# A change to a kernel

A Trainium2 kernel in Tile for eight cores. Each change is traced through the code before it is run; then its result is given, and at the end why.

## The inputs

From the reference program:

~~~python
kernel_name = 'mk_macaron_d1_jaxref_r8_7b21a2'
_drawn_inputs = setup_float32
def setup_float32(seed: int=0):
    np.random.seed(seed)
    _w = jnp.asarray
    def _L0_attn_setup():
        import jax, jax.numpy as jnp
        import numpy as np
        HIDDEN = 256
        N_HEADS = 16
        N_KV_HEADS = 4
        HEAD_DIM = 128
        THETA = 10000.0
        MASK_NEG = -2.3819763e+38
        def apply_rotary_emb(x, theta=THETA):
            B, S, H, D = x.shape
            half = D // 2
            freqs = 1.0 / theta ** (jnp.arange(0, D, 2, dtype=jnp.float32) / D)
            ang = jnp.arange(S, dtype=jnp.float32)[:, None] * freqs[None, :]
            cos = jnp.cos(ang)[None, :, None, :]
            sin = jnp.sin(ang)[None, :, None, :]
            xf = x.astype(jnp.float32)
            x1, x2 = (xf[..., :half], xf[..., half:])
            real = x1 * cos - x2 * sin
            imag = x1 * sin + x2 * cos
            return jnp.concatenate([real, imag], axis=-1).astype(x.dtype)
        key = jax.random.key(0)
        k1, k2, k3 = jax.random.split(key, 3)
        B, S = (2, 256)
        lim_qkv = 1.0 / np.sqrt(HIDDEN)
        lim_o = 1.0 / np.sqrt(N_HEADS * HEAD_DIM)
        x = jax.random.normal(k1, (B, S, HIDDEN), dtype=jnp.float32)
        Wqkv = jax.random.uniform(k2, (HIDDEN, (N_HEADS + 2 * N_KV_HEADS) * HEAD_DIM), minval=-lim_qkv, maxval=lim_qkv, dtype=jnp.float32)
        Wo = jax.random.uniform(k3, (N_HEADS * HEAD_DIM, HIDDEN), minval=-lim_o, maxval=lim_o, dtype=jnp.float32)
        return {'x': x, 'Wqkv': Wqkv, 'Wo': Wo}
    _L0_attn_in = _L0_attn_setup()
    def _L0_ffn_setup():
        import jax, jax.numpy as jnp
        import numpy as np
        B, T, D, F, E, K = (2, 128, 256, 96, 16, 2)
        key = jax.random.key(0)
        k0, k1, k2, k3, k4 = jax.random.split(key, 5)
        scale = 0.02
        return {'x': jax.random.normal(k0, (B, T, D), dtype=jnp.float32), 'router_w': jax.random.normal(k1, (D, E), dtype=jnp.float32) * scale, 'gate_w': jax.random.normal(k2, (E, D, F), dtype=jnp.float32) * scale, 'up_w': jax.random.normal(k3, (E, D, F), dtype=jnp.float32) * scale, 'down_w': jax.random.normal(k4, (E, F, D), dtype=jnp.float32) * scale}
    _L0_ffn_in = _L0_ffn_setup()
    _d = {'L0_attn_x': _L0_attn_in['x'], 'L0_attn_Wqkv': _L0_attn_in['Wqkv'], 'L0_attn_Wo': _L0_attn_in['Wo'], 'L0_ffn_router_w': _L0_ffn_in['router_w'], 'L0_ffn_gate_w': _L0_ffn_in['gate_w'], 'L0_ffn_up_w': _L0_ffn_in['up_w'], 'L0_ffn_down_w': _L0_ffn_in['down_w']}
    _x0 = _d['L0_attn_x']
    _d['L0_attn_x'] = jax.random.normal(jax.random.fold_in(jax.random.key(0), 1), (4, 512, 256), dtype=_x0.dtype)
    del _x0
    return _d
def setup_float32(seed=0):
    import zlib
    import numpy as np
    out = dict(_drawn_inputs(seed))
    spreads = {}
    factors = {'L0_ffn_router_w': 8.0,
     'L0_ffn_gate_w': 7.789,
     'L0_ffn_up_w': 7.719,
     'L0_ffn_down_w': 7.69}
    for name, (base, spread) in spreads.items():
        noise = np.random.default_rng([zlib.crc32(name.encode()), seed]).standard_normal(out[name].shape)
        drawn = base * np.exp(spread * noise) if base else spread * noise
        out[name] = jnp.asarray(drawn.astype(out[name].dtype))
    for name, factor in factors.items():
        out[name] = (out[name] * factor).astype(out[name].dtype)
    return out
def setup_inputs():
    return {k: jnp.asarray(v).astype(jnp.bfloat16) for k, v in setup_float32(0).items()}
~~~

## The kernel

This version passes the check below.

~~~python
import numpy as np
import ml_dtypes
from concourse import mybir, bass
from concourse.libnrt import PhysicalAddress
import concourse.replica_groups as rg
dt = mybir.dt
A = mybir.ActivationFunctionType
OP = mybir.AluOpType
F32, F16, BF = dt.float32, dt.float16, dt.bfloat16
PSUM = bass.MemoryType.PSUM
ENG = mybir.EngineType
def input_shard_spec():
    return {"L0_attn_x": (("core_a", "core_b"), None, None)}
def _tables():
    half = 64
    fr = 1.0 / 10000.0 ** (np.arange(0, 128, 2, dtype=np.float64) / 128)
    cs = np.zeros((2, 128, 2, 256), np.float32)
    bias = np.zeros((2, 128, 2), np.float32)
    for h in range(2):
        pos = np.concatenate([h * 128 + np.arange(128), (3 - h) * 128 + np.arange(128)])
        ang = (pos[None, :].astype(np.float32) * fr[:, None].astype(np.float32)).astype(np.float64)
        c, s = np.cos(ang), np.sin(ang)
        cs[h, :half, 0] = c
        cs[h, half:, 0] = c
        cs[h, :half, 1] = -s
        cs[h, half:, 1] = s
        bias[h, :, 0] = 0.0 if h == 1 else -1e30
        bias[h, :, 1] = 0.0 if h == 0 else -1e30
    sel = np.zeros((16, 4, 128), np.float32)
    for j in range(4):
        for p in range(128):
            e = 4 * j + p // 32
            sel[e, j, p] = 0.25
    perm = np.zeros((128, 128), np.float32)
    for d in range(128):
        perm[(d + 64) % 128, d] = 1.0
    return (cs.astype(ml_dtypes.bfloat16), bias, sel.astype(np.float16), np.eye(128, dtype=np.float16),
            perm.astype(ml_dtypes.bfloat16))
def kernel(tc, ins, outs):
    nc = tc.nc
    x = ins["L0_attn_x"]
    wqkv_d, wo_d = ins["L0_attn_Wqkv"], ins["L0_attn_Wo"]
    rw_d, gw_d, uw_d, dw_d = (ins["L0_ffn_" + n] for n in ("router_w", "gate_w", "up_w", "down_w"))
    out = outs[0]
    cs_n, bias_n, sel_n, id_n, perm_n = _tables()
    cs_d = nc.inline_tensor(cs_n, name="rope_cs")
    bias_d = nc.inline_tensor(bias_n, name="part_bias")
    sel_d = nc.inline_tensor(sel_n, name="sel_tab")
    perm_d = nc.inline_tensor(perm_n, name="perm_tab")
    id_d = nc.inline_tensor(id_n, name="ident_tab")
    from contextlib import ExitStack
    with ExitStack() as es:
        cst = es.enter_context(tc.tile_pool(name="cst", bufs=1))
        sm = es.enter_context(tc.tile_pool(name="sm", bufs=4))
        wk = es.enter_context(tc.tile_pool(name="wk", bufs=3))
        ps = es.enter_context(tc.tile_pool(name="ps", bufs=8, space=PSUM))
        gw = cst.tile([128, 2, 1536], BF, name="gw")
        uw = cst.tile([128, 2, 1536], BF, name="uw")
        def load_gu(eng, w, wd, j, k):
            eng.dma_start(out=w[:, k, j * 384:(j + 1) * 384].rearrange("d (e f) -> d e f", e=4),
                          in_=wd[4 * j:4 * j + 4, k * 128:(k + 1) * 128, :].rearrange("e d f -> d e f"))
        wz = cst.tile([128, 512], BF, name="wz")
        nc.vector.memset(wz[:], 0.0)
        hv = nc.vector.partition_id() % 2
        gat = [cst.tile([128, 8, 256], BF, name="gat%d" % t) for t in range(2)]
        for t in range(2):
            nc.vector.memset(gat[t][:], 0.0)
        xb4 = cst.tile([128, 4, 256], BF, name="xb4")
        xsrc = x[0].rearrange("(a p) d -> p a d", p=128)
        nc.sync.dma_start(out=xb4[:, 0:2], in_=xsrc[:, 0:2])
        nc.scalar.dma_start(out=xb4[:, 2:4], in_=xsrc[:, 2:4])
        ident = cst.tile([128, 128], F16, name="ident")
        nc.scalar.dma_start(out=ident[:], in_=id_d[:])
        load_gu(nc.sync, gw, gw_d, 0, 0)
        load_gu(nc.scalar, gw, gw_d, 0, 1)
        load_gu(nc.sync, uw, uw_d, 0, 0)
        load_gu(nc.sync, uw, uw_d, 0, 1)
        rw = cst.tile([128, 2, 16], BF, name="rw")
        nc.sync.dma_start(out=rw[:], in_=rw_d.rearrange("(k p) e -> p k e", p=128))
        for j in range(1, 4):
            for (w, wd) in ((gw, gw_d), (uw, uw_d)):
                for k in range(2):
                    load_gu(nc.sync, w, wd, j, k)
            if j == 1:
                sel = cst.tile([16, 4, 128], F16, name="sel")
                nc.sync.dma_start(out=sel[:], in_=sel_d[:])
        hh = nc.sync.partition_id() % 2
        dw = cst.tile([128, 12, 256], BF, name="dw")
        nc.sync.dma_start(out=dw[:].rearrange("p (j c) d -> p j c d", c=3),
                          in_=dw_d.rearrange("e f d -> (e f) d").rearrange("(j p c) d -> p j c d", j=4, c=3))
        wqkv = cst.tile([128, 2, 3072], BF, name="wqkv")
        wsrc = wqkv_d.rearrange("(k p) f -> p k f", p=128)
        nc.sync.dma_start(out=wqkv[:, :, 2048:3072], in_=wsrc[:, :, 2048:3072])
        nc.sync.dma_start(out=wqkv[:, :, 0:1024], in_=wsrc[:, :, 0:1024])
        perm = cst.tile([128, 128], BF, name="perm")
        nc.sync.dma_start(out=perm[:], in_=perm_d[:])
        cs = cst.tile([128, 2, 256], BF, name="cs")
        nc.sync.dma_start(out=cs[:], in_=cs_d[bass.ds(hh, 1)].rearrange("o p a t -> (o p) a t"))
        pb = cst.tile([128, 2], F32, name="pb")
        nc.sync.dma_start(out=pb[:], in_=bias_d[bass.ds(hh, 1)].rearrange("o p a -> (o p) a"))
        nc.sync.dma_start(out=wqkv[:, :, 1024:2048], in_=wsrc[:, :, 1024:2048])
        wo = cst.tile([128, 16, 256], BF, name="wo")
        nc.sync.dma_start(out=wo[:], in_=wo_d.rearrange("(h p) d -> p h d", p=128))
        nhalf = cst.tile([128, 1], F32, name="nhalf")
        nc.gpsimd.memset(nhalf[:], -0.5)
        dmy = cst.tile([128, 1], F32, name="dmy")
        nc.scalar.activation(dmy[:], nhalf[:, 0:1], A.Silu)
        kv = cst.tile([128, 2056], BF, name="kv")
        kvp = cst.tile([128, 2056], BF, name="kvp")
        kT = kv[:, 0:1024].rearrange("p (g t) -> p g t", g=4)
        vA = kv[:, 1024:2056].rearrange("p (t g d) -> p t g d", t=2, g=4)
        kTp = kvp[:, 0:1024].rearrange("p (g t) -> p g t", g=4)
        vAp = kvp[:, 1024:2056].rearrange("p (t g d) -> p t g d", t=2, g=4)
        for t in range(2):
            nc.gpsimd.memset(vA[:, t, :, 128:129], 1.0)
        def mm(shape=(128, 512), d=F32, name="mm"):
            return ps.tile(list(shape), d, name=name, tag="mm")
        def tsl(t):
            return slice(t * 128, (t + 1) * 128)
        xs = [xb4[:, bass.ds(hv, 1)].rearrange("p o d -> p (o d)"),
              xb4[:, bass.ds(3 - hv, 1)].rearrange("p o d -> p (o d)")]
        class Ln:
            def __init__(self, xin, add=None):
                self.x, self.add = xin, add
            def s0(self):
                nc.vector.tensor_tensor(self.x, self.add[0], self.add[1], op=OP.add)
            def s1(self):
                self.st = sm.tile([128, 6], F32, name="st")
                nc.vector.bn_stats(self.st[:], self.x)
            def s2(self):
                self.mv = sm.tile([128, 2], F32, name="mv")
                nc.vector.bn_aggr(self.mv[:], self.st[:])
            def s3(self):
                ve = sm.tile([128, 1], F32, name="ve")
                nc.vector.tensor_scalar(ve[:], self.mv[:, 1:2], 1e-5, None, OP.add)
                self.rs = sm.tile([128, 1], F32, name="rs")
                nc.gpsimd.tensor_tensor(self.rs[:], ve[:], nhalf[:], op=OP.pow)
            def s4(self):
                self.xm = wk.tile([128, 256], F32, name="xm")
                nc.vector.tensor_scalar(self.xm[:], self.x, self.mv[:, 0:1], None, OP.subtract)
            def a(self):
                if self.add:
                    self.s0()
                self.s1(); self.s2(); self.s3(); self.s4()
                return self
            def b(self):
                self.hi = wk.tile([128, 256], F16, name="hi")
                nc.vector.tensor_scalar(self.hi[:], self.xm[:], self.rs[:], None, OP.mult)
                return self
            def c(self):
                self.lo = wk.tile([128, 256], F16, name="lo")
                nc.vector.scalar_tensor_tensor(self.lo[:], self.xm[:], self.rs[:], self.hi[:], OP.mult, OP.subtract)
                return self
        def tpose(src, xT, t, cp):
            tp = mm(shape=(128, 2, 128), d=F16, name="tp")
            for k in range(2):
                nc.tensor.transpose(tp[:, k], src[:, k * 128:(k + 1) * 128], ident[:])
            cp(xT[:, :, tsl(t)], tp[:])
        class Moe:
            def __init__(self, nm):
                self.xT = cst.tile([128, 2, 256], F16, name="xT" + nm)
                self.lT = cst.tile([128, 2, 256], F16, name="lT" + nm)
                self.cT = cst.tile([16, 256], F16, name="cT" + nm)
                self.cb = [cst.tile([128, 4, 128], F16, name="cb%d%s" % (t, nm)) for t in range(2)]
                self.hs = {(t, j): cst.tile([128, 3, 128], F16, name="h%d%d%s" % (t, j, nm))
                           for t in range(2) for j in range(4)}
                self.ln, self.gu, self.su, self.ch = {}, {}, {}, {}
            def t_hi(self, t):
                tpose(self.ln[t].hi, self.xT, t, nc.vector.tensor_copy)
            def t_lo(self, t, cp):
                tpose(self.ln[t].lo, self.lT, t, cp)
            def router(self, tl):
                n = len(tl)
                lg = mm(shape=(128, n, 16), name="lg")
                for q, t in enumerate(tl):
                    i = 0
                    for src in (self.xT, self.lT):
                        for k in range(2):
                            nc.tensor.matmul(lg[:, q], src[:, k, tsl(t)], rw[:, k], start=i == 0, stop=i == 3)
                            i += 1
                m8 = sm.tile([128, n, 8], F32, name="m8_%d" % n)
                for q in range(n):
                    nc.vector.max(m8[:, q], lg[:, q])
                ss = sm.tile([128, n, 1], F32, name="ss%d" % n)
                nc.vector.tensor_tensor(ss[:], m8[:, :, 0:1], m8[:, :, 1:2], op=OP.add)
                z = sm.tile([128, n, 16], F32, name="z%d" % n)
                nc.vector.scalar_tensor_tensor(z[:], lg[:], 2.0, ss[:].broadcast_to([128, n, 16]), OP.mult, OP.subtract)
                th = sm.tile([128, n, 16], F32, name="th%d" % n)
                nc.scalar.activation(th[:], z[:], A.Tanh, scale=0.5)
                mk = sm.tile([128, n, 16], F32, name="mk%d" % n)
                nc.vector.tensor_tensor(mk[:], lg[:], m8[:, :, 1:2].broadcast_to([128, n, 16]), op=OP.is_ge)
                ch = sm.tile([128, n, 16], F16, name="ch%d" % n)
                nc.vector.scalar_tensor_tensor(ch[:], th[:], 1.0, mk[:], OP.add, OP.mult)
                for q, t in enumerate(tl):
                    self.ch[t] = ch[:, q]
            def ctr(self, tl):
                n = len(tl)
                ct = mm(shape=(16, n, 128), d=F16, name="ct")
                for q, t in enumerate(tl):
                    nc.tensor.transpose(ct[:, q], self.ch[t], ident[:])
                nc.vector.tensor_copy(self.cT[:, tl[0] * 128:(tl[-1] + 1) * 128], ct[:].rearrange("p t q -> p (t q)"))
            def cbm(self, t, cp):
                c = mm(shape=(128, 4, 128), name="cp")
                for j in range(4):
                    nc.tensor.matmul(c[:, j], sel[:, j], self.cT[:, tsl(t)], start=True, stop=True)
                cp(self.cb[t][:], c[:])
            def gum(self, t, j):
                gp, up = mm(shape=(128, 3, 128), name="gp"), mm(shape=(128, 3, 128), name="up")
                self.gu[t, j] = (gp, up)
                for (acc, w) in ((gp, gw), (up, uw)):
                    for c in range(3):
                        for k in range(2):
                            nc.tensor.matmul(acc[:, c], w[:, k, j * 384 + c:j * 384 + c + 382:3],
                                             self.xT[:, k, tsl(t)], start=k == 0, stop=k == 1)
            def act(self, t, j):
                gp, up = self.gu[t, j]
                s = wk.tile([128, 3, 128], F32, name="s")
                nc.scalar.activation(s[:], gp[:], A.Silu)
                su = wk.tile([128, 3, 128], F16, name="su", bufs=8)
                nc.vector.tensor_tensor(su[:], s[:], up[:], op=OP.mult)
                self.su[t, j] = su
            def hm(self, t, j, eng=None):
                (eng or nc.vector).tensor_tensor(self.hs[t, j][:], self.su[t, j][:],
                                                 self.cb[t][:, j:j + 1].broadcast_to([128, 3, 128]), op=OP.mult)
            def down(self, t, y, js):
                for j in js:
                    for c in range(3):
                        nc.tensor.matmul(y[:], self.hs[t, j][:, c], dw[:, 3 * j + c],
                                         start=(j == 0 and c == 0), stop=(j == 3 and c == 2))
        def ytile(t):
            return mm(shape=(128, 256), name="y%d" % t)
        es.enter_context(tc.manual_schedule(engines={ENG.PE, ENG.DVE, ENG.Activation}))
        vcopy, acopy = nc.vector.tensor_copy, nc.scalar.copy
        x1 = cst.tile([128, 2, 256], F32, name="x1")
        aT = cst.tile([128, 2, 256], F16, name="aT")
        m = Moe("a")
        for n in (512,) * 7 + (256,) * 3:
            wps = mm(name="warm")
            nc.tensor.matmul(wps[:, 0:n], wz[:, 0:128], wz[:, 0:n], start=True, stop=True)
        l0, l1 = m.ln[0], m.ln[1] = Ln(xs[0]), Ln(xs[1])
        l0.a(); l1.s1(); l1.s2(); l1.s3(); l0.b()
        m.t_hi(0)
        l1.s4(); l1.b()
        m.t_hi(1)
        l0.c(); l1.c()
        m.gum(0, 0); m.act(0, 0)
        for t in range(2):
            m.t_lo(t, acopy)
        m.router([0, 1])
        m.gum(1, 0); m.act(1, 0)
        m.gum(0, 1); m.act(0, 1)
        m.ctr([0, 1])
        m.gum(1, 1); m.act(1, 1)
        m.cbm(0, acopy); m.cbm(1, acopy)
        m.gum(0, 2); m.act(0, 2)
        for j in range(2):
            m.hm(0, j)
        m.gum(0, 3); m.act(0, 3)
        m.hm(0, 2)
        m.gum(1, 2); m.act(1, 2)
        m.hm(0, 3)
        m.gum(1, 3); m.act(1, 3)
        nc.scalar.activation(dmy[:], m.su[1, 3][:, 0, 0:1], A.Exp, scale=0.0)
        y = ytile(0)
        m.down(0, y, range(4))
        la = [Ln(x1[:, 0], (y[:], xs[0])), None]
        m.hm(1, 0); m.hm(1, 1)
        la[0].s0(); m.hm(1, 2); la[0].s1(); m.hm(1, 3); la[0].s2(); la[0].s3(); la[0].s4()
        y = ytile(1)
        m.down(1, y, range(4))
        la[1] = Ln(x1[:, 1], (y[:], xs[1]))
        la[0].b()
        la[1].s0(); la[1].s1()
        groups = [list(range(8))]
        def target(base, r):
            return PhysicalAddress.from_phys(rg.logical_to_physical_core_id(base + r))
        kraw = cst.tile([128, 4, 256], BF, name="kraw")
        raw = [cst.tile([128, 16, 128], BF, name="raw%d" % t) for t in range(2)]
        rot = [cst.tile([128, 16, 128], BF, name="rot%d" % t) for t in range(2)]
        qT = [cst.tile([128, 16, 128], BF, name="qT%d" % t) for t in range(2)]
        qc = {}
        def Kp(t):
            kp = mm(shape=(128, 4, 128), name="kp")
            for g in range(4):
                for k in range(2):
                    c0 = 2048 + g * 128
                    nc.tensor.matmul(kp[:, g], wqkv[:, k, c0:c0 + 128], aT[:, k, tsl(t)], start=k == 0, stop=k == 1)
            nc.scalar.copy(kraw[:, :, tsl(t)], kp[:])
        def Vp(t):
            vp = mm(shape=(128, 4, 128), name="vp")
            for k in range(2):
                nc.tensor.matmul(vp[:], aT[:, k, tsl(t)], wqkv[:, k, 2560:3072], start=k == 0, stop=k == 1)
            nc.scalar.copy(vA[:, t, :, 0:128], vp[:])
        rps = {}
        def Kr(t):
            rps[t] = mm(shape=(128, 4, 128), name="rp")
            nc.tensor.matmul(rps[t][:], perm[:], kraw[:, :, tsl(t)], start=True, stop=True)
        def Kf(t):
            kc = wk.tile([128, 4, 128], BF, name="kc")
            ks = wk.tile([128, 4, 128], BF, name="ks")
            nc.vector.tensor_tensor(kc[:], kraw[:, :, tsl(t)], cs[:, 0:1, tsl(t)].broadcast_to([128, 4, 128]), op=OP.mult)
            nc.vector.tensor_tensor(ks[:], rps[t][:], cs[:, 1:2, tsl(t)].broadcast_to([128, 4, 128]), op=OP.mult)
            nc.vector.tensor_tensor(kT[:, :, tsl(t)], kc[:], ks[:], op=OP.add)
        def Qp(t, g):
            qp = mm(shape=(128, 4, 128), name="qp")
            for a in range(4):
                for k in range(2):
                    c0 = g * 512 + a * 128
                    nc.tensor.matmul(qp[:, a], wqkv[:, k, c0:c0 + 128], aT[:, k, tsl(t)], start=k == 0, stop=k == 1)
            nc.scalar.copy(raw[t][:, 4 * g:4 * g + 4], qp[:])
            if g % 2 == 1:
                hs = slice(8 * (g // 2), 8 * (g // 2) + 8)
                nc.sync.dma_start(out=rot[t][0:64, hs], in_=raw[t][64:128, hs])
                nc.sync.dma_start(out=rot[t][64:128, hs], in_=raw[t][0:64, hs])
        def Qc(t, f, eng=None):
            hs = slice(8 * f, 8 * f + 8)
            qc[t, f] = wk.tile([128, 8, 128], BF, name="qc", bufs=4)
            (eng or nc.vector).tensor_tensor(qc[t, f][:], raw[t][:, hs], cs[:, 0:1, tsl(t)].broadcast_to([128, 8, 128]), op=OP.mult)
        def Qf(t, f):
            hs = slice(8 * f, 8 * f + 8)
            qs = wk.tile([128, 8, 128], BF, name="qs")
            nc.vector.tensor_tensor(qs[:], rot[t][:, hs], cs[:, 1:2, tsl(t)].broadcast_to([128, 8, 128]), op=OP.mult)
            nc.vector.tensor_tensor(qT[t][:, hs], qc[t, f][:], qs[:], op=OP.add)
        tpose(la[0].hi, aT, 0, vcopy)
        Kp(0); Vp(0)
        la[1].s2(); la[1].s3(); la[1].s4(); la[1].b()
        Qp(0, 0)
        Kr(0)
        Qp(0, 1)
        Qc(0, 0, nc.gpsimd)
        Kf(0)
        Qp(0, 2)
        tpose(la[1].hi, aT, 1, vcopy)
        Qp(0, 3)
        Qc(0, 1, nc.gpsimd)
        Kp(1); Vp(1)
        Qp(1, 0)
        Kr(1)
        Qf(0, 0)
        Kf(1)
        Qp(1, 1)
        Qf(0, 1)
        Qp(1, 2); Qp(1, 3)
        Qc(1, 0); Qc(1, 1)
        atT = [cst.tile([128, 16, 128], BF, name="atT%d" % t) for t in range(2)]
        SC = 128.0 ** -0.5
        with tc.collective(replica_groups=groups, shared_outs=[kvp[:], gat[0][:], gat[1][:]], sems=3) as cc:
            for arm in tc.SwitchCoreId([ENG.Pool], n=128):
                me = arm.logical % 8
                d = target(arm.logical - me, me ^ 1)
                cc.remote_dma(out_ap=kvp[:], in_ap=kv[:], pid=d.pnc, routing_id=d.rid,
                              dma_engine_mask=rg.get_dma_mask_from_physical(arm.pa.phys, d.phys),
                              remote_sem=cc.sems[0])
            cc.wait_inc(cc.sems[0], 16, acquire=[kvp[:]])
            BL = [(kT, vA, 0, 0, True, None), (kT, vA, 0, 1, False, None), (kT, vA, 1, 1, True, None),
                  (kTp, vAp, 0, 0, False, 0), (kTp, vAp, 0, 1, False, None), (kTp, vAp, 1, 1, False, 1)]
            pts, ans = {}, {}
            def S(g, n):
                kk, vv, bi, t, diag, bcol = BL[n]
                sp = mm(shape=(128, 4, 128), name="sp")
                nc.tensor.matmul(sp[:], kk[:, g, tsl(bi)], qT[t][:, 4 * g:4 * g + 4], start=True, stop=True)
                pt = wk.tile([128, 4, 128], BF, name="pt", bufs=16)
                if bcol is None:
                    nc.scalar.activation(pt[:], sp[:], A.Exp, scale=SC)
                else:
                    nc.scalar.activation(pt[:], sp[:], A.Exp, scale=SC, bias=pb[:, bcol:bcol + 1])
                if diag:
                    nc.gpsimd.affine_select(out=pt[:], in_=pt[:], pattern=[[0, 4], [1, 128]],
                                            compare_op=OP.is_ge, fill=0.0, base=0, channel_multiplier=-1)
                pts[g, n] = pt
            def AV(g, t, jp):
                if jp == 0:
                    ans[g, t] = wk.tile([128, 4, 128], F16, name="an", bufs=5)
                an = ans[g, t]
                ns = [n for n in range(6) if BL[n][3] == t]
                op = mm(shape=(128, 2, 129), name="op")
                for j in range(2):
                    for i, n in enumerate(ns):
                        nc.tensor.matmul(op[:, j], pts[g, n][:, 2 * jp + j], BL[n][1][:, BL[n][2], g],
                                         start=i == 0, stop=i == len(ns) - 1)
                rl = sm.tile([128, 2, 1], F32, name="rl")
                nc.vector.reciprocal(rl[:], op[:, :, 128:129])
                nc.vector.tensor_tensor(an[:, 2 * jp:2 * jp + 2], op[:, :, 0:128],
                                        rl[:].broadcast_to([128, 2, 128]), op=OP.mult)
            def T(g, t):
                tp = mm(shape=(128, 4, 128), d=F16, name="tp2")
                for j in range(4):
                    nc.tensor.transpose(tp[:, j], ans[g, t][:, j], ident[:])
                nc.vector.tensor_copy(atT[t][:, 4 * g:4 * g + 4], tp[:])
            yo = {}
            def O(t, hs):
                if t not in yo:
                    yo[t] = ytile(t)
                for h in hs:
                    nc.tensor.matmul(yo[t][:], atT[t][:, h], wo[:, h], start=h == 0, stop=h == 15)
            x2 = cst.tile([128, 2, 256], F32, name="x2")
            m = Moe("b")
            def AVf(g, t):
                AV(g, t, 0)
                AV(g, t, 1)
            for g in range(4):
                S(g, 0)
            S(0, 3); S(1, 3)
            AVf(0, 0)
            Qf(1, 0)
            S(2, 3)
            AVf(1, 0)
            S(3, 3)
            S(0, 1)
            AVf(2, 0)
            S(0, 2)
            AVf(3, 0)
            Qf(1, 1)
            T(0, 0)
            S(0, 4)
            T(1, 0)
            S(0, 5)
            T(2, 0)
            S(1, 1)
            T(3, 0)
            S(1, 2)
            O(0, range(0, 6))
            AV(0, 1, 0)
            S(1, 4)
            O(0, range(6, 12))
            S(1, 5)
            AV(0, 1, 1)
            O(0, range(12, 16))
            m.ln[0] = Ln(x2[:, 0], (yo[0][:], x1[:, 0])).a()
            S(2, 1)
            AV(1, 1, 0)
            m.ln[0].b()
            S(2, 2)
            T(0, 1)
            AV(1, 1, 1)
            S(2, 4)
            m.t_hi(0)
            m.ln[0].c()
            S(2, 5)
            m.t_lo(0, vcopy)
            T(1, 1)
            S(3, 1)
            m.router([0])
            AV(2, 1, 0)
            S(3, 2)
            O(1, range(0, 4))
            S(3, 4)
            m.ctr([0])
            AV(2, 1, 1)
            S(3, 5)
            O(1, range(4, 8))
            m.cbm(0, vcopy)
            T(2, 1)
            nc.scalar.activation(dmy[:], pts[3, 5][:, 0, 0:1], A.Silu, scale=0.0)
            AV(3, 1, 0)
            AV(3, 1, 1)
            m.gum(0, 0)
            T(3, 1)
            m.act(0, 0)
            O(1, range(8, 12))
            m.gum(0, 1)
            O(1, range(12, 16))
            l1 = m.ln[1] = Ln(x2[:, 1], (yo[1][:], x1[:, 1]))
            m.act(0, 1)
            l1.s0()
            m.hm(0, 0)
            l1.s1()
            m.hm(0, 1)
            l1.s2(); l1.s3(); l1.s4()
            m.gum(0, 2); m.act(0, 2)
            l1.b()
            m.gum(0, 3)
            m.t_hi(1)
            m.act(0, 3)
            l1.c()
            y = ytile(0)
            m.hm(0, 2)
            m.down(0, y, [0, 1])
            m.gum(1, 0)
            m.t_lo(1, acopy)
            m.act(1, 0)
            m.hm(0, 3)
            m.router([1])
            m.gum(1, 1); m.act(1, 1)
            m.down(0, y, [2])
            m.ctr([1])
            m.gum(1, 2); m.act(1, 2)
            m.cbm(1, acopy)
            m.gum(1, 3); m.act(1, 3)
            m.down(0, y, [3])
            def fin2(t, y):
                nc.vector.tensor_tensor(gat[t][:, t], y[:], x2[:, t], op=OP.add)
                for arm in tc.SwitchCoreId([ENG.Pool], n=128):
                    me = arm.logical % 8
                    base = arm.logical - me
                    if me == 0:
                        tot = 0
                        for r in range(1, 8):
                            mk = rg.get_dma_mask_from_physical(target(base, r).phys, arm.pa.phys)
                            tot += bin(mk).count("1")
                        cc.wait_inc(cc.sems[1 + t], tot, acquire=[gat[t][:]])
                    else:
                        d = target(base, 0)
                        mk = rg.get_dma_mask_from_physical(arm.pa.phys, d.phys)
                        b, h = me // 2, me % 2
                        cc.remote_dma(out_ap=gat[t][:, 2 * b + (h if t == 0 else 1 - h)], in_ap=gat[t][:, t],
                                      pid=d.pnc, routing_id=d.rid, dma_engine_mask=mk, remote_sem=cc.sems[1 + t])
                for i in range(2):
                    eng = nc.sync if i == 0 else nc.scalar
                    eng.dma_start(out=out.rearrange("b (k p) d -> p k b d", p=128)[:, 2 * t + i],
                                  in_=gat[t][:, i::2])
            for j in range(4):
                m.hm(1, j)
            fin2(0, y)
            y = ytile(1)
            m.down(1, y, range(4))
            fin2(1, y)
~~~

## The check

Each version is built for the chip and then run in the instruction-level simulator with its race detector on. The run must end, and the outputs must be finite and agree with the reference within bounds. A version can fail by a data race, a semaphore race, a deadlock, NaN or inf, wrong values, a read of memory that it has not written, or a refusal by the build. The simulator fills memory that was never written with NaN and refuses most reads of bytes that still belong to an earlier tile. Tile gives a tile its slot at its first write; tiles of one tag take their slots in the order in which the code first writes them, while other ready work may be reordered; a deadlock over slots is found when the kernel is built. The race detector takes semaphore waits and drains, with what follows from them, as order. Queue order serves between TensorE's matmuls and transposes, except in the row-tile case below; on another engine it does not order a compute instruction's write after an earlier compute instruction's read, whatever the distance. It also counts as data races, when nothing orders them, two engines on one PSUM bank and 32-partition quadrant, reads included; two matmuls from different row tiles of one tiling mode into one bank and quadrant; and two Pool instructions in which different Q7 cores both read or both write the same 16 partitions, the cores being counted from each operand's start partition. A wait on an engine's compute instruction covers its earlier compute instructions. Most reads of SBUF or PSUM bytes last written under another tensor's name are refused, padding included.

## Change 1, to the kernel above

~~~diff
--- before.py
+++ after.py
@@ -53,7 +53,7 @@
         cst = es.enter_context(tc.tile_pool(name="cst", bufs=1))
         sm = es.enter_context(tc.tile_pool(name="sm", bufs=4))
         wk = es.enter_context(tc.tile_pool(name="wk", bufs=3))
-        ps = es.enter_context(tc.tile_pool(name="ps", bufs=8, space=PSUM))
+        ps = es.enter_context(tc.tile_pool(name="ps", bufs=3, space=PSUM))
         gw = cst.tile([128, 2, 1536], BF, name="gw")
         uw = cst.tile([128, 2, 1536], BF, name="uw")
         def load_gu(eng, w, wd, j, k):
@@ -105,16 +105,17 @@
         nc.gpsimd.memset(nhalf[:], -0.5)
         dmy = cst.tile([128, 1], F32, name="dmy")
         nc.scalar.activation(dmy[:], nhalf[:, 0:1], A.Silu)
-        kv = cst.tile([128, 2056], BF, name="kv")
-        kvp = cst.tile([128, 2056], BF, name="kvp")
-        kT = kv[:, 0:1024].rearrange("p (g t) -> p g t", g=4)
-        vA = kv[:, 1024:2056].rearrange("p (t g d) -> p t g d", t=2, g=4)
-        kTp = kvp[:, 0:1024].rearrange("p (g t) -> p g t", g=4)
-        vAp = kvp[:, 1024:2056].rearrange("p (t g d) -> p t g d", t=2, g=4)
+        kv = [cst.tile([128, 1028], BF, name="kv%d" % t) for t in range(2)]
+        kvp = [cst.tile([128, 1028], BF, name="kvp%d" % t) for t in range(2)]
+        kT, vA, kTp, vAp = ([q[t][:, a:b].rearrange("p (g d) -> p g d", g=4) for t in range(2)]
+                            for (q, a, b) in ((kv, 0, 512), (kv, 512, 1028), (kvp, 0, 512), (kvp, 512, 1028)))
         for t in range(2):
-            nc.gpsimd.memset(vA[:, t, :, 128:129], 1.0)
-        def mm(shape=(128, 512), d=F32, name="mm"):
-            return ps.tile(list(shape), d, name=name, tag="mm")
+            nc.gpsimd.memset(vA[t][:, :, 128:129], 1.0)
+        def pa(shape=(128, 512), d=F32, name="pa"):
+            return ps.tile(list(shape), d, name=name, tag="pa")
+        def pv(shape=(128, 512), d=F32, name="pv"):
+            return ps.tile(list(shape), d, name=name, tag="pv")
+        vcopy, acopy = nc.vector.tensor_copy, nc.scalar.copy
         def tsl(t):
             return slice(t * 128, (t + 1) * 128)
         xs = [xb4[:, bass.ds(hv, 1)].rearrange("p o d -> p (o d)"),
@@ -152,7 +153,7 @@
                 nc.vector.scalar_tensor_tensor(self.lo[:], self.xm[:], self.rs[:], self.hi[:], OP.mult, OP.subtract)
                 return self
         def tpose(src, xT, t, cp):
-            tp = mm(shape=(128, 2, 128), d=F16, name="tp")
+            tp = (pv if cp is vcopy else pa)(shape=(128, 2, 128), d=F16, name="tp")
             for k in range(2):
                 nc.tensor.transpose(tp[:, k], src[:, k * 128:(k + 1) * 128], ident[:])
             cp(xT[:, :, tsl(t)], tp[:])
@@ -166,12 +167,12 @@
                            for t in range(2) for j in range(4)}
                 self.ln, self.gu, self.su, self.ch = {}, {}, {}, {}
             def t_hi(self, t):
-                tpose(self.ln[t].hi, self.xT, t, nc.vector.tensor_copy)
+                tpose(self.ln[t].hi, self.xT, t, vcopy)
             def t_lo(self, t, cp):
                 tpose(self.ln[t].lo, self.lT, t, cp)
             def router(self, tl):
                 n = len(tl)
-                lg = mm(shape=(128, n, 16), name="lg")
+                lg = pv(shape=(128, n, 16), name="lg")
                 for q, t in enumerate(tl):
                     i = 0
                     for src in (self.xT, self.lT):
@@ -195,17 +196,17 @@
                     self.ch[t] = ch[:, q]
             def ctr(self, tl):
                 n = len(tl)
-                ct = mm(shape=(16, n, 128), d=F16, name="ct")
+                ct = pv(shape=(16, n, 128), d=F16, name="ct")
                 for q, t in enumerate(tl):
                     nc.tensor.transpose(ct[:, q], self.ch[t], ident[:])
                 nc.vector.tensor_copy(self.cT[:, tl[0] * 128:(tl[-1] + 1) * 128], ct[:].rearrange("p t q -> p (t q)"))
             def cbm(self, t, cp):
-                c = mm(shape=(128, 4, 128), name="cp")
+                c = (pv if cp is vcopy else pa)(shape=(128, 4, 128), name="cp")
                 for j in range(4):
                     nc.tensor.matmul(c[:, j], sel[:, j], self.cT[:, tsl(t)], start=True, stop=True)
                 cp(self.cb[t][:], c[:])
             def gum(self, t, j):
-                gp, up = mm(shape=(128, 3, 128), name="gp"), mm(shape=(128, 3, 128), name="up")
+                gp, up = pa(shape=(128, 3, 128), name="gp"), pv(shape=(128, 3, 128), name="up")
                 self.gu[t, j] = (gp, up)
                 for (acc, w) in ((gp, gw), (up, uw)):
                     for c in range(3):
@@ -228,43 +229,47 @@
                         nc.tensor.matmul(y[:], self.hs[t, j][:, c], dw[:, 3 * j + c],
                                          start=(j == 0 and c == 0), stop=(j == 3 and c == 2))
         def ytile(t):
-            return mm(shape=(128, 256), name="y%d" % t)
+            return ps.tile([128, 256], F32, name="y%d" % t, tag="py", bufs=2)
         es.enter_context(tc.manual_schedule(engines={ENG.PE, ENG.DVE, ENG.Activation}))
-        vcopy, acopy = nc.vector.tensor_copy, nc.scalar.copy
         x1 = cst.tile([128, 2, 256], F32, name="x1")
         aT = cst.tile([128, 2, 256], F16, name="aT")
         m = Moe("a")
-        for n in (512,) * 7 + (256,) * 3:
-            wps = mm(name="warm")
-            nc.tensor.matmul(wps[:, 0:n], wz[:, 0:128], wz[:, 0:n], start=True, stop=True)
+        def warm(*ns):
+            for n in ns:
+                wps = ps.tile([128, 512], F32, name="warm", tag="py", bufs=2)
+                nc.tensor.matmul(wps[:, 0:n], wz[:, 0:128], wz[:, 0:n], start=True, stop=True)
+        warm(*((512,) * 8 + (256,) * 2))
         l0, l1 = m.ln[0], m.ln[1] = Ln(xs[0]), Ln(xs[1])
-        l0.a(); l1.s1(); l1.s2(); l1.s3(); l0.b()
+        l0.a(); l1.s1(); l1.s2(); l1.s3(); l1.s4(); l0.b()
         m.t_hi(0)
-        l1.s4(); l1.b()
+        warm(512)
+        l1.b()
         m.t_hi(1)
         l0.c(); l1.c()
+        warm(512)
         m.gum(0, 0); m.act(0, 0)
         for t in range(2):
             m.t_lo(t, acopy)
+        m.gum(1, 0)
         m.router([0, 1])
-        m.gum(1, 0); m.act(1, 0)
+        m.act(1, 0)
         m.gum(0, 1); m.act(0, 1)
         m.ctr([0, 1])
         m.gum(1, 1); m.act(1, 1)
         m.cbm(0, acopy); m.cbm(1, acopy)
         m.gum(0, 2); m.act(0, 2)
-        for j in range(2):
-            m.hm(0, j)
+        m.hm(0, 0, nc.gpsimd); m.hm(0, 1, nc.gpsimd); m.hm(1, 0, nc.gpsimd)
         m.gum(0, 3); m.act(0, 3)
         m.hm(0, 2)
-        m.gum(1, 2); m.act(1, 2)
+        m.gum(1, 2)
         m.hm(0, 3)
-        m.gum(1, 3); m.act(1, 3)
-        nc.scalar.activation(dmy[:], m.su[1, 3][:, 0, 0:1], A.Exp, scale=0.0)
+        m.act(1, 2)
+        m.hm(1, 1, nc.gpsimd)
         y = ytile(0)
         m.down(0, y, range(4))
         la = [Ln(x1[:, 0], (y[:], xs[0])), None]
-        m.hm(1, 0); m.hm(1, 1)
+        m.gum(1, 3); m.act(1, 3)
+        nc.scalar.activation(dmy[:], m.su[1, 3][:, 0, 0:1], A.Exp, scale=0.0)
         la[0].s0(); m.hm(1, 2); la[0].s1(); m.hm(1, 3); la[0].s2(); la[0].s3(); la[0].s4()
         y = ytile(1)
         m.down(1, y, range(4))
@@ -280,29 +285,29 @@
         qT = [cst.tile([128, 16, 128], BF, name="qT%d" % t) for t in range(2)]
         qc = {}
         def Kp(t):
-            kp = mm(shape=(128, 4, 128), name="kp")
+            kp = pa(shape=(128, 4, 128), name="kp")
             for g in range(4):
                 for k in range(2):
                     c0 = 2048 + g * 128
                     nc.tensor.matmul(kp[:, g], wqkv[:, k, c0:c0 + 128], aT[:, k, tsl(t)], start=k == 0, stop=k == 1)
             nc.scalar.copy(kraw[:, :, tsl(t)], kp[:])
         def Vp(t):
-            vp = mm(shape=(128, 4, 128), name="vp")
+            vp = pa(shape=(128, 4, 128), name="vp")
             for k in range(2):
                 nc.tensor.matmul(vp[:], aT[:, k, tsl(t)], wqkv[:, k, 2560:3072], start=k == 0, stop=k == 1)
-            nc.scalar.copy(vA[:, t, :, 0:128], vp[:])
+            nc.scalar.copy(vA[t][:, :, 0:128], vp[:])
         rps = {}
         def Kr(t):
-            rps[t] = mm(shape=(128, 4, 128), name="rp")
+            rps[t] = pv(shape=(128, 4, 128), name="rp")
             nc.tensor.matmul(rps[t][:], perm[:], kraw[:, :, tsl(t)], start=True, stop=True)
         def Kf(t):
             kc = wk.tile([128, 4, 128], BF, name="kc")
             ks = wk.tile([128, 4, 128], BF, name="ks")
             nc.vector.tensor_tensor(kc[:], kraw[:, :, tsl(t)], cs[:, 0:1, tsl(t)].broadcast_to([128, 4, 128]), op=OP.mult)
             nc.vector.tensor_tensor(ks[:], rps[t][:], cs[:, 1:2, tsl(t)].broadcast_to([128, 4, 128]), op=OP.mult)
-            nc.vector.tensor_tensor(kT[:, :, tsl(t)], kc[:], ks[:], op=OP.add)
+            nc.vector.tensor_tensor(kT[t], kc[:], ks[:], op=OP.add)
         def Qp(t, g):
-            qp = mm(shape=(128, 4, 128), name="qp")
+            qp = pa(shape=(128, 4, 128), name="qp")
             for a in range(4):
                 for k in range(2):
                     c0 = g * 512 + a * 128
@@ -321,44 +326,49 @@
             qs = wk.tile([128, 8, 128], BF, name="qs")
             nc.vector.tensor_tensor(qs[:], rot[t][:, hs], cs[:, 1:2, tsl(t)].broadcast_to([128, 8, 128]), op=OP.mult)
             nc.vector.tensor_tensor(qT[t][:, hs], qc[t, f][:], qs[:], op=OP.add)
-        tpose(la[0].hi, aT, 0, vcopy)
-        Kp(0); Vp(0)
-        la[1].s2(); la[1].s3(); la[1].s4(); la[1].b()
-        Qp(0, 0)
-        Kr(0)
-        Qp(0, 1)
-        Qc(0, 0, nc.gpsimd)
-        Kf(0)
-        Qp(0, 2)
-        tpose(la[1].hi, aT, 1, vcopy)
-        Qp(0, 3)
-        Qc(0, 1, nc.gpsimd)
-        Kp(1); Vp(1)
-        Qp(1, 0)
-        Kr(1)
-        Qf(0, 0)
-        Kf(1)
-        Qp(1, 1)
-        Qf(0, 1)
-        Qp(1, 2); Qp(1, 3)
-        Qc(1, 0); Qc(1, 1)
         atT = [cst.tile([128, 16, 128], BF, name="atT%d" % t) for t in range(2)]
         SC = 128.0 ** -0.5
-        with tc.collective(replica_groups=groups, shared_outs=[kvp[:], gat[0][:], gat[1][:]], sems=3) as cc:
-            for arm in tc.SwitchCoreId([ENG.Pool], n=128):
-                me = arm.logical % 8
-                d = target(arm.logical - me, me ^ 1)
-                cc.remote_dma(out_ap=kvp[:], in_ap=kv[:], pid=d.pnc, routing_id=d.rid,
-                              dma_engine_mask=rg.get_dma_mask_from_physical(arm.pa.phys, d.phys),
-                              remote_sem=cc.sems[0])
-            cc.wait_inc(cc.sems[0], 16, acquire=[kvp[:]])
+        with tc.collective(replica_groups=groups, shared_outs=[kvp[0][:], kvp[1][:], gat[0][:], gat[1][:]], sems=4) as cc:
+            def send(t):
+                for arm in tc.SwitchCoreId([ENG.Pool], n=128):
+                    me = arm.logical % 8
+                    d = target(arm.logical - me, me ^ 1)
+                    cc.remote_dma(out_ap=kvp[t][:], in_ap=kv[t][:], pid=d.pnc, routing_id=d.rid,
+                                  dma_engine_mask=rg.get_dma_mask_from_physical(arm.pa.phys, d.phys),
+                                  remote_sem=cc.sems[3 * t])
+            tpose(la[0].hi, aT, 0, vcopy)
+            Qp(0, 0); Qp(0, 1)
+            la[1].s2(); la[1].s3(); la[1].s4(); la[1].b()
+            Qc(0, 0, nc.gpsimd)
+            Kp(0); Vp(0)
+            Qp(0, 2)
+            Kr(0)
+            Kf(0)
+            send(0)
+            tpose(la[1].hi, aT, 1, vcopy)
+            Qp(0, 3)
+            Qc(0, 1, nc.gpsimd)
+            Kp(1); Vp(1)
+            Qp(1, 0)
+            Kr(1)
+            Qf(0, 0)
+            Kf(1)
+            Qp(1, 1)
+            Qc(1, 0)
+            send(1)
+            Qp(1, 2)
+            Qf(0, 1)
+            Qp(1, 3)
+            Qc(1, 1)
+            for t in range(2):
+                cc.wait_inc(cc.sems[3 * t], 16, acquire=[kvp[t][:]])
             BL = [(kT, vA, 0, 0, True, None), (kT, vA, 0, 1, False, None), (kT, vA, 1, 1, True, None),
                   (kTp, vAp, 0, 0, False, 0), (kTp, vAp, 0, 1, False, None), (kTp, vAp, 1, 1, False, 1)]
             pts, ans = {}, {}
             def S(g, n):
                 kk, vv, bi, t, diag, bcol = BL[n]
-                sp = mm(shape=(128, 4, 128), name="sp")
-                nc.tensor.matmul(sp[:], kk[:, g, tsl(bi)], qT[t][:, 4 * g:4 * g + 4], start=True, stop=True)
+                sp = pa(shape=(128, 4, 128), name="sp")
+                nc.tensor.matmul(sp[:], kk[bi][:, g], qT[t][:, 4 * g:4 * g + 4], start=True, stop=True)
                 pt = wk.tile([128, 4, 128], BF, name="pt", bufs=16)
                 if bcol is None:
                     nc.scalar.activation(pt[:], sp[:], A.Exp, scale=SC)
@@ -373,17 +383,17 @@
                     ans[g, t] = wk.tile([128, 4, 128], F16, name="an", bufs=5)
                 an = ans[g, t]
                 ns = [n for n in range(6) if BL[n][3] == t]
-                op = mm(shape=(128, 2, 129), name="op")
+                op = pv(shape=(128, 2, 129), name="op")
                 for j in range(2):
                     for i, n in enumerate(ns):
-                        nc.tensor.matmul(op[:, j], pts[g, n][:, 2 * jp + j], BL[n][1][:, BL[n][2], g],
+                        nc.tensor.matmul(op[:, j], pts[g, n][:, 2 * jp + j], BL[n][1][BL[n][2]][:, g],
                                          start=i == 0, stop=i == len(ns) - 1)
                 rl = sm.tile([128, 2, 1], F32, name="rl")
                 nc.vector.reciprocal(rl[:], op[:, :, 128:129])
                 nc.vector.tensor_tensor(an[:, 2 * jp:2 * jp + 2], op[:, :, 0:128],
                                         rl[:].broadcast_to([128, 2, 128]), op=OP.mult)
             def T(g, t):
-                tp = mm(shape=(128, 4, 128), d=F16, name="tp2")
+                tp = pv(shape=(128, 4, 128), d=F16, name="tp2")
                 for j in range(4):
                     nc.tensor.transpose(tp[:, j], ans[g, t][:, j], ident[:])
                 nc.vector.tensor_copy(atT[t][:, 4 * g:4 * g + 4], tp[:])
@@ -398,18 +408,18 @@
             def AVf(g, t):
                 AV(g, t, 0)
                 AV(g, t, 1)
-            for g in range(4):
-                S(g, 0)
+            S(0, 0); S(1, 0)
             S(0, 3); S(1, 3)
+            S(2, 0); S(3, 0)
             AVf(0, 0)
-            Qf(1, 0)
             S(2, 3)
             AVf(1, 0)
+            Qf(1, 0)
             S(3, 3)
+            AVf(2, 0)
             S(0, 1)
-            AVf(2, 0)
+            AVf(3, 0)
             S(0, 2)
-            AVf(3, 0)
             Qf(1, 1)
             T(0, 0)
             S(0, 4)
~~~

### Trace

1. Hunks in order.
 - The pool `ps` goes from 8 slots under tag "mm" to 3 under "pa", 3 under "pv" and 2 under "py".
 - `kv`/`kvp` become lists of two [128,1028] tiles, with views as lists.
 - `vcopy, acopy` move up, and `tpose` and `cbm` choose the tag by `cp is vcopy`.
 - `router`, `ctr`, `gum`, `Kp`, `Vp`, `Kr`, `Qp`, `S`, `AV` and `T` take pa or pv. `ytile` and `warm` take py.
 - The first MoE is reordered. Three `hm` of the first half and `hm(1,1)` go to gpsimd, and `gum(1,3)` moves behind `down(0)`.
 - The projections move inside the collective, with `send(t)` on `sems[3*t]`, `sems=4` and two waits.
 - The first attention steps are reordered.

2. PSUM space: 3 + 3 + 2 = 8 slots of one padded bank each. The Trainium skill's PSUM page gives 8 banks of 2 KiB per partition. The largest tiles are [128,512] fp32 = 2048 B. `op` is 2·129·4 = 1032 B and the fp16 transposes are smaller. It fits exactly.

3. The new views: `kv` 0:512 is 4·128, and 512:1028 is 516 = 4·129. The generator unpacks into four lists in the order kT, vA, kTp, vAp. `vA[t][:, :, 128:129]` is memset, and `vA[t][:, :, 0:128]` is written by `Vp`. `kT[t]` is written whole by `Kf`. So all 1028 columns of `kv[t]` are written under its own name before a send. In `S`, `kk[bi][:, g]` is [128,128]. In `AV`, `BL[n][1][BL[n][2]][:, g]` is [128,129], matching `op[:, j]`. Indices agree.

4. Does `cp is vcopy` hold where DVE copies? `vcopy` is bound once. `t_hi` passes `vcopy`, and so do `tpose(la[0].hi, aT, 0, vcopy)`, `t_lo(0, vcopy)` and `cbm(0, vcopy)`. The others, `tpose(la[1].hi, aT, 1, vcopy)` apart, pass `acopy`. A wrong tag would not alter values. The name `pa` does not hide `arm.pa`, which is an attribute.

5. Slot cycles in the first MoE, where PE, DVE and Activation keep code order. For pv:
 - #1 and #2 are the `t_hi` tiles, #3 up(0,0), #4 up(1,0), #5 `lg`, #6 up(0,1), #7 `ct`, #8 up(1,1).
 - #4 needs #1, copied earlier on DVE.
 - #5 needs #2, likewise.
 - #6 needs #3, released by su(0,0), ahead of the router's DVE work.
 - #7 needs #5, released by `mk`, which precedes the `ch` that its transposes read.
 - #8 needs #4, released by su(1,0), which follows the router ops and needs only Silu(1,0).

 Could Activation block? Its order is Silu(0,0), two `t_lo` copies, Tanh, Silu(1,0). Tanh needs `lg`, whose matmuls come after up(1,0) and need the two copies, which precede Tanh. No cycle. For pa: #1 gp(0,0), #2 and #3 `t_lo`, #4 gp(1,0) needing Silu(0,0), #5 gp(0,1) needing the first copy, #7 and #8 `cbm` needing Silu(1,0) and Silu(0,1). All of these releases precede.

6. Tail of the first MoE: `gum(1,2)`, DVE `hm(0,3)`, `act(1,2)`, then `down(0)`. `down(0)` reads hs(0,0) and hs(0,1) from Pool, and hs(0,2) and hs(0,3) from DVE. The Pool operands `su`, `cb` and `hs` are SBUF, so the ban on GpSimd with PSUM is kept. All start at partition 0, so each Q7 core stays on its own 16 partitions. hm(1,0) follows act(1,0) and `cbm(1)`, and hm(1,1) follows act(1,1). hm(1,2) and hm(1,3) remain on DVE, the latter after act(1,3). `down(1)` thus has four written tiles.

7. py with 2 slots: 12 warm tiles are PE-written and never read, so PE order frees them. `y0` and `y1` are freed by `la[0].s0` and `la[1].s0`. `yo[0]` and `yo[1]` follow. The second `ytile(0)` is first written after `O(1, range(12, 16))`, and needs `yo[0]`, freed by the `.a()` call far earlier. Could it wait on `yo[1]` instead? With two slots `yo[0]`'s is already free. The last `ytile(1)` needs `yo[1]`, freed by `l1.s0()`. No cycle.

8. Projections inside the collective.
 - Qc(0,0) follows Qp(0,0) and Qp(0,1), which write raw[0] heads 0–7.
 - Qc(0,1) follows Qp(0,3), Qc(1,0) follows Qp(1,1), and Qc(1,1) follows Qp(1,3).
 - Kr(0) follows Kp(0), and Kf(0) follows Kr(0).
 - Qf(0,0) and Qf(0,1) find their `qc` entries. Four `qc` tiles match bufs=4.
 - `la[1].b()` precedes the second `tpose`. Its `xm` is the fourth of 3 slots and needs l0's, last read in `l0.c()`. The `hi` case is alike.

9. Semaphores: `send(0)` raises peer `sems[0]` and `send(1)` raises `sems[3]`, while `fin2` uses 1 and 2. Four are declared. Each wait of 16 is met only by its own transfer. This heeds the DMA page's warning that two transfers in flight sharing one semaphore can satisfy a wait early. The wait value keeps its old meaning, since the pair and mask are unchanged.

10. Could Pool wait before its own send and lock both cores? In the code both sends precede both waits. `send(1)` needs Kf(1), which on DVE follows Qf(0,0), which needs Pool's Qc(0,0). That in turn needs Qp(0,0), Qp(0,1) and the `cs` load. No link of this chain depends on a wait, so the code order is free of cycles. Pool is not among the manually scheduled engines. How the builder keeps collective calls in order is not printed; a lift of a wait above its send is the remaining risk.

11. Races on `kvp`: each tile has its own `acquire=[kvp[t][:]]`. `S(g,3)` and `S(g,4)` read kvp[0], `S(g,5)` reads kvp[1], all coded after both waits. `kv[1]` is written while `kv[0]` is being sent, but they are separate tiles, so the bytes are disjoint. Both `kvp` tiles are listed in `shared_outs`.

12. Attention order: AVf(0,0) needs pts (0,0) and (0,3). AVf(1,0) needs S(1,3), AVf(2,0) needs S(2,3), and AVf(3,0) needs S(3,3). All come before. S(0,1) needs qT[1] heads 0–3 from Qf(1,0), coded before it. S(2,1) comes after Qf(1,1). For pt, the 17th tile S(2,1) needs the first freed by AVf(0,0), and the 24th, S(3,5), needs the 8th, S(3,3), freed by AVf(3,0). Five `an` bufs: the fifth is AV(0,1,0), and AV(1,1,0) needs T(0,0), done.

13. Second MoE in pv: up(0,0), `tp2` of T(3,1), up(0,1) are three. up(0,2) needs the `tp2` of T(3,1), copied earlier on DVE. up(0,3) and the `t_hi(1)` tile follow act(0,1) and act(0,2) releases. up(1,0) needs up(0,2) or the `t_hi` copy, both earlier on DVE. `router([1])` needs the `t_hi(1)` tile, copied earlier on DVE. pa passes the same test: the acopy tile of `t_lo(1)` precedes Silu(1,0), while Silu(0,3) is already ahead.

14. Bank conflicts: pa tiles are read by Activation only, pv and py by DVE only, and each bank is handed over by slot release. Within `gp` the column groups finish one by one before the next start flag, so clearing the bank's bits does no harm.

15. Weighing: no fault was found. The riskiest new access is the read of `kvp[1]` filled by the second send. `cc.wait_inc(cc.sems[3 * t], 16, acquire=[kvp[t][:]])` closes it. The residue is Pool ordering of sends and waits, which would show as a hang. The forecast is a pass.

Verdict before the run: it passes the check (chance of passing: 83 in 100).

### Result

The version passed the check.

## Why change 1 passed

A near version failed with a semaphore race:

~~~text
concourse.bass_interp.WorkerRaceCondition: Worker process crashed during simulation: 1 (exit code 1)
Worker 1 raised bass_rust.SemaphoreRace: core 1 (I-1709) increments semaphore 103:collective_2_88 from 16 to 32 and is ordered neither after PE (I-4509)'s wait for it >= 16 nor after core 1 (I-572) (incremented it to 16), which that wait counted: on hardware it may land first and be what that wait saw instead.
~~~

From that version to this one:

~~~diff
--- before.py
+++ after.py
@@ -336,5 +336,5 @@
                     cc.remote_dma(out_ap=kvp[t][:], in_ap=kv[t][:], pid=d.pnc, routing_id=d.rid,
                                   dma_engine_mask=rg.get_dma_mask_from_physical(arm.pa.phys, d.phys),
-                                  remote_sem=cc.sems[2 + t])
+                                  remote_sem=cc.sems[3 * t])
             tpose(la[0].hi, aT, 0, vcopy)
             Qp(0, 0); Qp(0, 1)
@@ -362,5 +362,5 @@
             Qc(1, 1)
             for t in range(2):
-                cc.wait_inc(cc.sems[2 + t], 16, acquire=[kvp[t][:]])
+                cc.wait_inc(cc.sems[3 * t], 16, acquire=[kvp[t][:]])
             BL = [(kT, vA, 0, 0, True, None), (kT, vA, 0, 1, False, None), (kT, vA, 1, 1, True, None),
                   (kTp, vAp, 0, 0, False, 0), (kTp, vAp, 0, 1, False, None), (kTp, vAp, 1, 1, False, 1)]
~~~

The riskiest place is the count that guards `kvp[0]`. By default `cc.wait_inc` executes nothing. This core's later reads and writes of the buffers in `acquire=` wait for the count, so any other transfer that raises the slot must be ordered after those waits or after the increments that they count.

`remote_sem=cc.sems[3 * t]` gives slots 0 and 3 to the two sends, and `fin2` uses `cc.sems[1 + t]`, slots 1 and 2. With `sems=4`, the four users are disjoint.

The near version's `cc.sems[2 + t]` gave slots 2 and 3. Then `send(0)` and `fin2(1, y)` both raised slot 2. The message names `collective_2_88`. Core 1 is the partner (`me ^ 1`) of core 0, and in `fin2` it also pushes to core 0. Likely I-572 is core 1's `send(0)`, which brought the count to 16, and I-1709 its `fin2(1, y)` transfer, 16 to 32. PE (I-4509), likely on core 0, is probably the first matmul on `kvp[0]`, waiting for 16.

Nothing orders core 1's second transfer on that slot after that wait or after the first transfer. It could supply the 16 while `kvp[0]` is still stale. The rule is the detector's, stated in the message.

On a chip. No chip run of this version is shown, and a pass in the simulator leaves that open.

The trace in hindsight. The forecast was right. Step 9 decided it: slots 0 and 3 against 1 and 2, four in all.

Step 1 is false in "Three `hm` of the first half": the diff sends hm(0,0), hm(0,1) and hm(1,0) to gpsimd, two with t = 0 and one with t = 1. Step 6 treats them correctly.

Step 10 is false in "a lift of a wait above its send is the remaining risk": on these slots `cc.wait_inc` without `block_collective=True` executes nothing and itself holds no Pool instruction. That doubt rested on a guess about the builder and falls by this rule. Step 15 repeats it in "The residue is Pool ordering of sends and waits", which is false for the same reason.

Step 13 is false in "follow act(0,1) and act(0,2) releases": up(0,3) takes the slot of up(0,0), freed by `act(0, 0)`, and the `t_hi(1)` tile that of up(0,1), freed by `act(0, 1)`. The conclusion of no cycle stands. The pass also settles the slot counts for the build.

To carry over. When a collective is split into several sends with one semaphore slot each, list every slot index over all `t` beside those of the other transfers in that collective, and check that no receiver's count can be met by a different transfer.
